# A change to a kernel

A Trainium2 kernel in raw Bass. Each change is traced through the code before it is run; then its result is given, and at the end why.

## The inputs

From the reference program:

~~~python
kernel_name = 'mk_gnn_preln_d1_gnn_r8_5a9f36'
_drawn_inputs = setup_inputs
def setup_inputs(seed: int=0):
    np.random.seed(seed)
    _w = jnp.asarray
    def _rec_inputs():
        import jax
        import jax.numpy as jnp
        _gk = jax.random.key(seed)
        x = -0.000202 + 1 * jax.random.normal(jax.random.fold_in(_gk, 1), (6250, 64), jnp.float32)
        src = jax.random.randint(jax.random.fold_in(_gk, 2), (200000,), 0, 6250, jnp.int32)
        dst = jax.random.randint(jax.random.fold_in(_gk, 3), (200000,), 0, 6250, jnp.int32)
        _o = jnp.argsort(dst, stable=True)
        src = src[_o]
        dst = dst[_o]
        return (x, src, dst)
    x, src, dst = _rec_inputs()
    def _L0_gnn_setup():
        import jax, jax.numpy as jnp
        import numpy as np
        N_NODES = 12500
        N_EDGES = 200000
        D = 64
        def _ngcf_conv(x, W1, W2, src, dst, n_nodes):
            ones = jnp.ones(src.shape[0], dtype=x.dtype)
            deg_out = jnp.clip(jax.ops.segment_sum(ones, src, num_segments=n_nodes), 1.0)
            deg_in = jnp.clip(jax.ops.segment_sum(ones, dst, num_segments=n_nodes), 1.0)
            norm = jax.lax.rsqrt(deg_out[src] * deg_in[dst])
            h_src = x[src]
            h_dst = x[dst]
            msg = (h_src @ W1 + h_src * h_dst @ W2) * norm[:, None]
            agg = jax.ops.segment_sum(msg, dst, num_segments=n_nodes)
            return x @ W1 + agg
        key = jax.random.key(seed)
        ks = jax.random.split(key, 8)
        s = 1.0 / np.sqrt(D)
        return {'x': jax.random.normal(ks[0], (N_NODES, D), dtype=jnp.float32), 'edge_src': jax.random.randint(ks[1], (N_EDGES,), 0, N_NODES, dtype=jnp.int32), 'edge_dst': jax.random.randint(ks[2], (N_EDGES,), 0, N_NODES, dtype=jnp.int32), 'W1_1': jax.random.normal(ks[3], (D, D), dtype=jnp.float32) * s, 'W2_1': jax.random.normal(ks[4], (D, D), dtype=jnp.float32) * s, 'W1_2': jax.random.normal(ks[5], (D, D), dtype=jnp.float32) * s, 'W2_2': jax.random.normal(ks[6], (D, D), dtype=jnp.float32) * s}
    _L0_gnn_all = _L0_gnn_setup()
    _L0_gnn_in = {k: v for k, v in _L0_gnn_all.items() if k in ('W1_1', 'W2_1', 'W1_2', 'W2_2')}
    del _L0_gnn_all
    return {'x': x, 'src': src, 'dst': dst, 'L0_gnn_W1_1': _L0_gnn_in['W1_1'], 'L0_gnn_W2_1': _L0_gnn_in['W2_1'], 'L0_gnn_W1_2': _L0_gnn_in['W1_2'], 'L0_gnn_W2_2': _L0_gnn_in['W2_2']}
def setup_inputs(seed=0):
    import zlib
    import numpy as np
    out = dict(_drawn_inputs(seed))
    spreads = {}
    factors = {}
    for name, (base, spread) in spreads.items():
        noise = np.random.default_rng([zlib.crc32(name.encode()), seed]).standard_normal(out[name].shape)
        drawn = base * np.exp(spread * noise) if base else spread * noise
        out[name] = jnp.asarray(drawn.astype(out[name].dtype))
    for name, factor in factors.items():
        out[name] = (out[name] * factor).astype(out[name].dtype)
    return out
~~~

## The kernel

This version passes the check below. Parts that the changes do not touch are left out, as marked.

~~~python
from contextlib import ExitStack
import concourse.bass as bass
from concourse import mybir
from concourse.alu_op_type import AluOpType as ALU
FP32 = mybir.dt.float32
BF16 = mybir.dt.bfloat16
FP16 = mybir.dt.float16
FP8 = mybir.dt.float8e4
FP8E5 = mybir.dt.float8e5
I32 = mybir.dt.int32
U32 = mybir.dt.uint32
I16 = mybir.dt.int16
# ... lines 13 to 15 left out
NODES, D, EDGES = 6250, 64, 200000
P, Q = 125, 50
BLOCKS = 49
WORDS = 16
PERWORD = 8
GROUPS = BLOCKS * WORDS
TILES, ROWS = 7, 112
PER_TILE = BLOCKS // TILES
SPAN = 384
STEPS = SPAN // 128
BSTEPS = WORDS * STEPS
GRAIN = 16
# ... lines 28 to 33 stand in the diff
SAVED_RING = 2
EARLY_TILES = 4
EPS = 1e-5
# ... lines 37 to 46 left out
USTEPS = BSTEPS // 2
UPT = 2 * PER_TILE
KEYLEN = GROUPS * STEPS * 2
STACKLEN = 2 * PER_TILE * SPAN
# ... lines 51 to 56 left out
class Chain:
    def __init__(self, eng, sem):
        self.eng, self.sem, self.n = eng, sem, 0
    def __call__(self, ins):
        self.n += 1
        ins.then_inc(self.sem, 1)
# ... lines 63 to 66 left out
def node_rows(dram, s, b0, b1):
    rows = 32
    if b1 == BLOCKS and b0 == BLOCKS - 1:
        rows = len(range(128 * b0 + s, NODES, 4))
    return bass.AP(dram.tensor, dram.offset + (128 * b0 + s) * D, [[4 * D, rows], [128 * D, b1 - b0], [1, D]]), rows
def gnn(nc, x, src, dst, w1_1, w2_1, w1_2, w2_2, out):
    weights = (w1_1, w2_1, w1_2, w2_2)
    with ExitStack() as ctx:
        flag = ctx.enter_context(nc.sbuf_tensor("flag", [1, 1], I32))
        with ExitStack() as c:
            fast_path(nc, c, x, src, dst, weights, out, flag)
        ok = nc.values_load(flag[0:1, 0:1], min_val=0, max_val=1)
        with nc.If(ok == 0):
            with ExitStack() as c:
                general_path(nc, general_start(nc, c, x, src, dst, weights, out))
def fast_path(nc, c, x, src, dst, weights, out, flag):
    def sb(name, shape, dt):
        return c.enter_context(nc.sbuf_tensor(name, shape, dt))
    def ps(name, shape, dt=FP32):
# ... lines 86 to 92 stand in the diff
    dst_main = dst.rearrange("(p c) -> p c", p=SROWS)
    words = sb("words", [128, BLOCKS, Q, WORDS], U16)
    x_sb = sb("x_sb", [128, BLOCKS, D], FP32)
# ... lines 96 to 101 left out
    work = sb("work", [128, 4 * SPAN], I32)
    p_rows = sb("p_rows_sb", [ROWS, SPAN], BF16)
    q_rows = sb("q_rows", [ROWS, SPAN], FP16)
    rows = sb("rows", [ROWS, 3, SPAN], FP16)
    select = sb("select", [96, WORDS * (Q - 1)], FP16)
    part_i = sb("part_i", [96, 1], I32)
    part_f = sb("part_f", [96, 1], FP32)
    word_no = sb("word_no", [96, WORDS], FP32)
    mask = sb("mask", [96, WORDS], FP32)
# ... lines 111 to 118 stand in the diff
    begin = sb("begin", [ROWS, TILES], FP32)
    begin_i = sb("begin_i", [ROWS, TILES], U32)
    ident = sb("ident", [128, 128], FP32)
    identb = sb("identb", [128, 128], BF16)
    iota_p = sb("iota_p", [128, 128], BF16)
    onesb = sb("onesb", [128, 1], BF16)
# ... lines 125 to 149 left out
    for t in range(TILES):
        at = t * 4 * SPAN if t < EARLY_TILES else (BLOCKS - 9 + 2 * (t - EARLY_TILES)) * Q * WORDS
        home = late if t < EARLY_TILES else flat_words
        fine.append(home[0:ROWS, at:at + 4 * SPAN].bitcast(I32).rearrange("p (k e) -> p k e", k=2))
    parts1 = late[:].rearrange("p (q c) -> p q c", c=PITCH)
# ... lines 155 to 165 stand in the diff
    of_v = words_late[0:96, 640:640 + 3 * (Q - 1)].rearrange("p (k v) -> p k v", k=3)
    parts0 = los_flat[:, 0:BLOCKS * PITCH].bitcast(FP16).rearrange("p (q c) -> p q c", c=PITCH)
    scaled = los_flat[:, 128 * 64:128 * 64 + 2 * BLOCKS * D].bitcast(FP32).rearrange("p (q f) -> p q f", f=D)
    keys = mixed[:, 0:KEYLEN].rearrange("p (s t) -> p s t", t=2)
    stack = mixed[:, KEYLEN:KEYLEN + STACKLEN].bitcast(FP16).rearrange("p (a j e) -> p a j e", a=2, j=PER_TILE)
    tiles = mixed[:, 0:Q * 128].bitcast(FP8).rearrange("p (a q c) -> p a q c", a=2, c=128)
    tile_words = mixed[:, 0:Q * 128].bitcast(I32).rearrange("p (a q c) -> p a q c", a=2, c=32)
    q_i = work[0:ROWS, 0:SPAN]
    p_i = work[0:ROWS, SPAN:2 * SPAN]
    place = work[0:ROWS, 2 * SPAN:3 * SPAN].bitcast(FP32)
# ... lines 176 to 178 left out
    g1 = [work_f[:, (4 + i) * D:(5 + i) * D] for i in range(2)]
    pair = [work_f[:, (6 + 2 * i) * D:(8 + 2 * i) * D].rearrange("p (k f) -> p k f", k=2) for i in range(2)]
    pair_t = [work_f[:, (10 + 2 * i) * D:(12 + 2 * i) * D] for i in range(2)]
    slab = [ps(f"slab{i}", [128, 512]) for i in range(2)]
    diff = [ps(f"diff{i}", [128, 2, 512]) for i in range(2)]
# ... lines 184 to 190 stand in the diff
    turn_z = [diff[1][:, i] for i in range(2)]
    t_ps = [turn_t, slab[0]]
    sum_ps = slab[1]
# ... lines 194 to 216 stand in the diff
    weights_ready = sem("weights_ready")
    words_copied = sem("words_copied")
    hist_added = sem("hist_added")
    turned = sem("turned")
# ... lines 221 to 224 left out
    dve_steps = sem("dve_steps")
# ... lines 226 to 260 left out
    BEGIN = {t: UPT * (t - 1) - 8 for t in range(2, TILES)}
    DECODE = {u0 + after: (t, step) for t, u0 in BEGIN.items() for step, after in enumerate((0, 1, 2, 8, 9))}
# ... lines 263 to 269 stand in the diff
    STD_AFTER, STD_BESIDE = 42, 25
    APPLY = 51
# ... lines 272 to 277 left out
    def pairs_beside(u):
        first = 3 * (u // 2) + 4
        return [m for m in ((first, first + 1) if u % 2 == 0 else (first + 2,)) if m < UNITS * STEPS // 2]
    with nc.Block() as block:
        @block.sync
        def _(sp):
            def load_x():
                sp.wait_ge(x_zeroed, 1)
                for s in range(4):
                    for b0, b1 in ((0, BLOCKS - 1), (BLOCKS - 1, BLOCKS)):
                        part, n = node_rows(x, s, b0, b1)
# ... lines 289 to 309 stand in the diff
                    sp.dma_start(stack[32 * k:32 * k + 16, t % 2],
                                 rtab[:, k].rearrange("(j i) e -> i j e", j=PER_TILE)).then_inc(stack_in, 16)
                if t == 1:
                    load_x()
            for b0, b1 in STORES:
                sp.wait_ge(y_ready, b1)
                for s in range(4):
                    part, n = node_rows(out, s, b0, b1)
                    sp.dma_start(part, x_sb[32 * s:32 * s + n, b0:b1]).then_inc(y_out, 16)
            sp.wait_ge(y_out, 16 * 4 * len(STORES))
# ... lines 320 to 325 stand in the diff
                           allow_small_or_imprecise_dtypes=True).then_inc(consts, 1)
            nc.gpsimd.iota(iota_p[:], [[1, 4], [4, 32]], base=0, channel_multiplier=0,
                           allow_small_or_imprecise_dtypes=True).then_inc(consts, 1)
            nc.gpsimd.iota(of_v[:, 1], [[1, Q - 1]], base=-MID, channel_multiplier=0,
                           allow_small_or_imprecise_dtypes=True).then_inc(consts, 1)
            nc.gpsimd.iota(part_i[:], [[0, 1]], base=0, channel_multiplier=1).then_inc(consts, 1)
            nc.gpsimd.iota(word_no[:], [[1, WORDS]], base=0, channel_multiplier=0,
                           allow_small_or_imprecise_dtypes=True).then_inc(consts, 1)
            nc.gpsimd.memset(identb[:], 0.0).then_inc(consts, 1)
            nc.gpsimd.memset(ident[:], 0.0).then_inc(consts, 1)
            pool.wait_ge(consts, 8)
            nc.gpsimd.affine_select(out=identb[:], in_=identb[:], compare_op=ALU.not_equal, fill=1.0,
# ... lines 338 to 354 stand in the diff
                both = saved[:, b % SAVED_RING]
                nc.gpsimd.tensor_tensor(out=hist[:], in0=hist[:], in1=both[:, :, 0:Q - 1].bitcast(I32),
                                        op=ALU.add).then_inc(hist_added, 1)
                low = both[:, :, Q - 1:COLS].bitcast(U16).rearrange("p i (w q k) -> p q i w k", w=8, k=2)
                nc.gpsimd.tensor_scalar(words[:, b, 0:Q - 1, :].rearrange("p q (i w) -> p q i w", i=2), low[:, :, :, :, 0],
                                        1.0, 0.0, ALU.mult, ALU.add).then_inc(words_copied, 1)
            p = Chain(pool, pool_steps)
# ... lines 362 to 368 stand in the diff
                    p(nc.gpsimd.tensor_scalar(q_rows[:], q_i, -float(MID), 1.0, ALU.add, ALU.mult))
                elif step == 2:
                    nc.gpsimd.tensor_scalar(place, targets, offset[:, t:t + 1], 2048.0, ALU.add,
                                            ALU.mult).then_inc(place_ready, 1)
                elif step == 3:
                    pool.wait_ge(exact_ready, t - 1)
                    p(nc.gpsimd.tensor_tensor(out=rows[:, 1], in0=q_rows[:], in1=rows[:, 0], op=ALU.mult))
                else:
                    nc.gpsimd.tensor_tensor(out=rows[:, 2], in0=q_rows[:], in1=rows[:, 1],
                                            op=ALU.mult).then_inc(rows_ready, 1)
            def moments(n):
# ... lines 380 to 384 left out
                elif n == 1:
                    p(nc.gpsimd.tensor_scalar(neg_mean[:], neg_mean[:], -0.5, 0.0, ALU.mult, ALU.add))
                    p(nc.gpsimd.tensor_tensor(out=spread[:, 0], in0=spread[:, 0], in1=spread[:, 0], op=ALU.mult))
                else:
                    p(nc.gpsimd.tensor_tensor(out=spread[:, 1], in0=stats[:, :, 2], in1=stats[:, :, 5], op=ALU.add))
                    p(nc.gpsimd.tensor_scalar(spread[:, 0], spread[:, 0], D / 4.0, 0.0, ALU.mult, ALU.add))
                    nc.gpsimd.tensor_tensor(out=var[:], in0=spread[:, 0], in1=spread[:, 1],
                                            op=ALU.add).then_inc(var_ready, 1)
            def apply_norm(step, i):
                qs = slice(i * PIECE, (i + 1) * PIECE)
                if step == 0:
                    p(nc.gpsimd.tensor_tensor(out=h[:, qs], in0=x_sb[:, qs],
                                              in1=neg_mean[:, qs].unsqueeze(2).to_broadcast([128, PIECE, D]), op=ALU.add))
                else:
# ... lines 399 to 410 stand in the diff
            pool.wait_ge(consts, 12)
            nc.gpsimd.memset(norms[0:D], 165.0).then_inc(consts, 1)
            pool.wait_ge(consts, 13)
# ... lines 414 to 427 stand in the diff
                    moments(MOMENTS[u])
                if u == APPLY:
# ... lines 430 to 433 left out
        def _(dve):
            v = Chain(dve, dve_steps)
            nc.vector.memset(stack[0:96], 0.0).then_inc(stack_zeroed, 1)
            nc.vector.memset(onesb[:], 1.0)
            v(nc.vector.memset(ones[:], 1.0))
            dve.wait_ge(consts, 8)
# ... lines 440 to 444 left out
            v(nc.vector.tensor_scalar(of_v[0:32, 2], of_v[0:32, 0], -1.0, 1.0, ALU.mult, ALU.add))
            v(nc.vector.tensor_scalar(of_v[32:64, 2], of_v[32:64, 1], 2.0, None, ALU.mult))
            v(nc.vector.memset(of_v[64:96, 2], -1.0))
            nc.vector.tensor_tensor(out=select[:].rearrange("p (w v) -> p w v", w=WORDS),
                                    in0=of_v[:, 2].unsqueeze(1).to_broadcast([96, WORDS, Q - 1]),
# ... lines 450 to 481 stand in the diff
                                               ALU.mult).then_inc(rows_ready, 1)
            def weigh(t):
# ... lines 484 to 490 stand in the diff
                steps = slice(b * BSTEPS, (b + 1) * BSTEPS)
                dve.wait_ge(keys_ready, b // PER_TILE + 1)
                if b >= LOS_RING:
                    dve.wait_ge(slab_ready, 2 * (b - LOS_RING + 1))
                key = keys[:, steps, :].unsqueeze(2).to_broadcast([128, BSTEPS, 64, 2])
                val = (iota_ps.rearrange("e (v t) -> e v t", t=2).unsqueeze(1)
# ... lines 497 to 508 left out
            def second_scale():
                dve.wait_ge(bound_ready, 1)
                nc.vector.tensor_reduce(out=bound[:], in_=bound_ps, axis=AX.X, op=ALU.max).then_inc(bound_read, 1)
# ... lines 512 to 515 left out
                v(nc.vector.tensor_scalar(scale1[:].bitcast(I32), power[:].bitcast(I32), -1.0, float(254 << 23),
                                          ALU.mult, ALU.add))
                v(nc.vector.tensor_scalar(scale1[:], scale1[:], 2.0 ** 14, None, ALU.mult))
                v(nc.vector.tensor_scalar(unscale1[:], power[:], 2.0 ** -14 / UNIT, None, ALU.mult))
            def unpack(n):
                if n >= 2:
                    dve.wait_ge(acc_ready, n - 1)
                packed = words[:, n % BLOCKS].rearrange("p q w -> p (q w)").bitcast(I32).rearrange(
                    "p (q w) -> p q w", w=WORDS // 2)
                for s in range(4):
                    to = tile_words[:, n % 2, :, 8 * s:8 * s + 8]
                    if s == 0:
                        ins = nc.vector.tensor_scalar(to, packed, 0x03030303, None, ALU.bitwise_and)
                    else:
# ... lines 530 to 541 stand in the diff
                    weigh(WEIGH_BESIDE[b])
                if b == FIRST_SCALE:
                    first_scale()
# ... lines 545 to 569 left out
            def low_piece(i):
                qs = slice(i * PIECE, (i + 1) * PIECE)
                dve.wait_ge(hi0_ready, i + 1)
                nc.vector.tensor_tensor(out=parts0[:, qs, D:2 * D], in0=scaled[:, qs], in1=parts0[:, qs, 0:D],
                                        op=ALU.subtract).then_inc(parts0_ready, 1)
# ... lines 575 to 582 left out
            def sums(n):
# ... lines 584 to 591 left out
                nc.vector.scalar_tensor_tensor(s_sum[a], acc[a][:, D:2 * D], unscale, s_hi[a],
                                               ALU.mult, ALU.add).then_inc(s_ready, 1)
# ... lines 594 to 600 left out
                nc.vector.scalar_tensor_tensor(pair[a][:, 0], h[:, b], root[:, b:b + 1], s_sum[a],
                                               ALU.mult, ALU.add).then_inc(pair_ready, 1)
# ... lines 603 to 606 left out
            def finish(n):
                b, a = n % BLOCKS, n % 2
                dve.wait_ge(z_ready, n + 1)
                if n < BLOCKS:
# ... lines 611 to 615 left out
                    nc.vector.tensor_tensor(out=parts1[:, b, D:2 * D], in0=g1[a], in1=parts1[:, b, 0:D],
                                            op=ALU.subtract).then_inc(parts1_ready, 1)
                else:
                    nc.vector.scalar_tensor_tensor(x_sb[:, b], turn_z[a][:, 0:D], rdi[:, b:b + 1], x_sb[:, b],
                                                   ALU.mult, ALU.add).then_inc(y_ready, 1)
            for n in range(POSITIONS + 1):
                if n > 0:
                    finish(n - 1)
                if n == BLOCKS:
                    dve.wait_ge(root_ready, BLOCKS)
                    nc.vector.tensor_reduce(out=totals[:, 1:2], in_=deg_in[:], axis=AX.X,
                                            op=ALU.add).then_inc(totals_ready, 1)
                if n == BLOCKS + 4:
                    dve.wait_ge(totals_summed, 1)
                    v(nc.vector.tensor_scalar(checks[:], sum_ps[0:1, 0:2], float(EDGES), None, ALU.is_equal))
                    v(nc.vector.tensor_tensor(out=flag[:], in0=checks[:, 0:1], in1=checks[:, 1:2], op=ALU.mult))
                if n < POSITIONS:
                    if n >= BLOCKS:
                        dve.wait_ge(z_used, min(n - BLOCKS + 1, BLOCKS))
                    sums(n)
                    if n + 2 < POSITIONS:
# ... lines 637 to 647 stand in the diff
                    pe.wait_ge(keys_ready, t)
                if t == 2:
                    pe.wait_ge(bound_read, 1)
                for j in range(STEPS):
                    ins = nc.tensor.matmul(turn_t[:, j * ROWS:(j + 1) * ROWS], p_rows[:, j * 128:(j + 1) * 128],
                                           identb[0:ROWS, 0:ROWS], start=True, stop=True)
                ins.then_inc(turned, 1)
            def weigh_hots(m):
                if m >= 2:
                    pe.wait_ge(weights_ready, m - 1)
                for bank, (u, k) in enumerate(slots(m)):
# ... lines 659 to 665 stand in the diff
                                           stack[0:80, t % 2, j, k * 128:(k + 1) * 128],
                                           select[0:80, i * HALF:(i + 1) * HALF], start=True, stop=True)
                ins.then_inc(diff_ready, 1)
            def products(u):
# ... lines 670 to 673 left out
                mine = slab[u % 2][:]
                for step in range(USTEPS):
                    group = step // STEPS
                    to = bass.AP(mine.tensor, mine.offset, [mine.ap[0], [(group + 1) * BLOCKS, 2], [1, BLOCKS]])
                    pairs = hots[:, u % HOT_RING, step].bitcast(FP8E5).rearrange("e (v k) -> e k v", k=2)
                    ins = nc.tensor.matmul(to, los[:, u // 2 % LOS_RING, u % 2 * USTEPS + step], pairs,
                                           start=(step == 0), stop=(step == USTEPS - 1), skip_group_check=True)
                ins.then_inc(slab_ready, 1)
# ... lines 682 to 688 stand in the diff
                    for m in pairs_beside(u):
# ... lines 690 to 695 stand in the diff
                    pe.wait_ge(wabs_ready, 1)
                    pe.wait_ge(consts, 14)
# ... lines 698 to 719 left out
            for n in range(POSITIONS):
# ... lines 721 to 727 left out
                for q in range(BLOCKS):
# ... lines 729 to 732 left out
                    ins = nc.tensor.matmul(acc[a][:, 0:width], tiles[:, a, q], parts[:, q, 0:width],
# ... lines 734 to 742 left out
                ins.then_inc(acc_ready, 1)
# ... lines 744 to 746 left out
        def _(act):
            def save_keys(t):
                act.wait_ge(turned, t + 1)
                to = keys[:, t * ROWS * STEPS:(t + 1) * ROWS * STEPS, :].rearrange("e (i j) d -> e j i d", j=STEPS)
                nc.scalar.activation(to, turn_t[:, 0:STEPS * ROWS].rearrange("e (j i) -> e j i", j=STEPS)
                                     .unsqueeze(3).to_broadcast([128, STEPS, ROWS, 2]), ACT.Copy).then_inc(keys_ready, 1)
            def save_weights(m):
# ... lines 754 to 757 left out
                to = hots[:, u % HOT_RING, k]
                step = ((u1 - u) * USTEPS + k1 - k) * BLOCKS
                nc.scalar.activation(bass.AP(to.tensor, to.offset, [to.ap[0], [step, 2], [STEPS * BLOCKS, 8], [1, BLOCKS]]),
                                     diff[m % 2][:, :, 0:HALF].rearrange("p i (g v) -> p i g v", v=BLOCKS),
                                     ACT.Relu, scale=BOTH / EDGE_UNIT).then_inc(weights_ready, 1)
            def save_words(u):
                act.wait_ge(slab_ready, u + 1)
                if u // 2 >= SAVED_RING:
                    act.wait_ge(words_copied, u // 2 - SAVED_RING + 1)
                    act.wait_ge(hist_added, u // 2 - SAVED_RING + 2)
# ... lines 768 to 773 stand in the diff
                for m in pairs_beside(u):
                    save_weights(m)
                if u in KEYS_AFTER:
                    save_keys(KEYS_AFTER[u])
                if u == STD_AFTER:
                    act.wait_ge(var_ready, 1)
                    act.wait_ge(consts, 14)
# ... lines 781 to 797 left out
            for n in range(POSITIONS + 1):
                if n:
                    save_t(n - 1)
                    if n - 1 < BLOCKS:
                        act.wait_ge(g1_ready, n)
                        nc.scalar.activation(parts1[:, n - 1, 0:D], g1[(n - 1) % 2], ACT.Copy).then_inc(hi1_ready, 1)
# ... lines 804 to 821 left out
def general_start(nc, c, x, src, dst, weights, out):
    kit = Kit()
    def sb(name, shape, dt, c=c):
        return c.enter_context(nc.sbuf_tensor(name, shape, dt))
    def ps(name, shape, c=c, dt=FP32):
        return c.enter_context(nc.psum_tensor(name, shape, dt))
    def sem(name, c=c):
        return c.enter_context(nc.semaphore(name))
    kit.sb, kit.ps, kit.sem = sb, ps, sem
    kit.src, kit.dst = src, dst
# ... lines 832 to 841 left out
    with ExitStack() as c1:
# ... lines 843 to 852 left out
        with nc.Block() as block:
            @block.sync
            def _(sp):
# ... lines 856 to 860 left out
            def _(pool):
                p = Chain(pool, pool_steps)
                p(nc.gpsimd.memset(ident[:], 0.0))
                p(nc.gpsimd.affine_select(out=ident[:], in_=ident[:], compare_op=ALU.not_equal, fill=1.0,
                                          base=0, pattern=[[-1, 128]], channel_multiplier=1))
            @block.vector
            def _(dve):
# ... lines 868 to 872 left out
                nc.vector.tensor_tensor(out=h[0:P], in0=h[0:P], in1=mean[:].unsqueeze(2).to_broadcast([P, Q, D]),
                                        op=ALU.add).then_inc(centred, 1)
                dve.wait_ge(squared, 1)
                v(nc.vector.tensor_reduce(out=var[:], in_=sq[:], axis=AX.X, op=ALU.add))
                nc.vector.tensor_scalar(var[:], var[:], 1.0 / D, EPS, ALU.mult, ALU.add).then_inc(var_ready, 1)
# ... lines 878 to 882 left out
            def _(pe):
                pe.wait_ge(loaded, 80)
            @block.scalar
            def _(act):
# ... lines 887 to 891 left out
def general_path(nc, kit):
    x_v, out_v, src, dst = kit.x_v, kit.out_v, kit.src, kit.dst
    sb, ps, sem, tally = kit.sb, kit.ps, kit.sem, kit.tally
    ident, ones, wt, h, rdo, rdi = kit.ident, kit.ones, kit.wt, kit.h, kit.rdo, kit.rdi
    TILES = EDGES // P
    gtab = nc.dram_tensor("g_table", [NODES, D], FP32, kind="Internal").ap()
    stab = nc.dram_tensor("s_table", [NODES + P, D], FP32, kind="Internal").ap()
    with ExitStack() as c:
# ... lines 900 to 914 left out
        rows = sb("e_rows", [P, D], FP32, c)
# ... lines 916 to 923 left out
        with ExitStack() as c1:
            pch = sem("e_pch", c1)
            with nc.Block() as block:
                @block.gpsimd
                def _(pool):
# ... lines 929 to 934 left out
                    p(nc.gpsimd.iota(spare[:], [[0, 1]], base=NODES, channel_multiplier=1,
                                     allow_small_or_imprecise_dtypes=True))
        def scatter(name, to, gather):
            with ExitStack() as c1:
# ... lines 939 to 949 left out
                PER_TILE = 48 if gather else 32
                with nc.Block() as block:
                    @block.sync
                    def _(sp):
# ... lines 954 to 958 left out
                        with sp.Fori(0, TILES) as t:
# ... lines 960 to 964 left out
                            if gather:
                                sp.dma_start(from_i[:], src.rearrange("(t p) -> t p", p=P)[bass.ds(t, 1), :]
                                             .rearrange("o p -> p o").bitcast(U32)).then_inc(indices, 16)
                        sp.wait_ge(tile_free, TILES + 1)
                        sp.dma_start(s[:].rearrange("p q f -> p (q f)"),
                                     stab[0:NODES].rearrange("(p q) f -> p (q f)", p=P)).then_inc(s_in, 16)
                        sp.wait_ge(s_in, 16)
                    @block.gpsimd
                    def _(pool):
                        pool.wait_ge(tables, 32 if gather else 16)
                        pool.sem_inc(tile_free, 1)
                        with pool.Fori(0, TILES) as t:
                            if gather:
                                wait_alone(pool, indices, t * PER_TILE + PER_TILE, tally)
                                nc.gpsimd.indirect_dma_start(
                                    out=rows[:], out_offset=None, in_=gtab,
                                    in_offset=bass.IndirectOffsetOnAxis(ap=from_i[:], axis=0)).then_inc(gathered, 16)
                            wait_alone(pool, put_ready, t + 1, tally)
                            wait_alone(pool, sums_ready, t + 1, tally)
                            nc.gpsimd.indirect_dma_start(
                                out=stab, out_offset=bass.IndirectOffsetOnAxis(ap=put[:], axis=0), in_=sums[:],
                                in_offset=None, compute_op=ALU.add).then_inc(scattered, 16)
# ... lines 987 to 989 left out
                    def _(dve):
                        with dve.Fori(0, TILES) as t:
                            wait_alone(dve, indices, t * PER_TILE + PER_TILE, tally)
# ... lines 993 to 1002 left out
                            nc.vector.tensor_tensor(out=gap[:], in0=spare[:], in1=to_f[:],
                                                    op=ALU.subtract).then_inc(index_steps, 1)
                            wait_alone(dve, index_steps, t * 4 + 4, tally)
                            nc.vector.scalar_tensor_tensor(put[:], gap[:], repeats[:], to_f[:], ALU.mult,
                                                           ALU.add).then_inc(put_ready, 1)
# ... lines 1008 to 1011 left out
                    def _(pe):
# ... lines 1013 to 1023 left out
        turned = sem("e_turned", c)
# ... lines 1025 to 1029 left out
        for n, (to, r) in enumerate(((src, rdo), (dst, rdi))):
            scatter(f"e_deg{n}", to, False)
            with nc.Block() as block:
                @block.vector
                def _(dve):
# ... lines 1035 to 1039 left out
                def _(act):
                    act.wait_ge(clipped, n + 1)
                    nc.scalar.activation(r[0:P], r[0:P], ACT.Sqrt).then_inc(rooted, 1)
        for layer in range(2):
            with nc.Block() as block:
                @block.vector
                def _(dve):
# ... lines 1047 to 1050 left out
            with ExitStack() as c1:
# ... lines 1052 to 1054 left out
                with nc.Block() as block:
                    @block.vector
                    def _(dve):
                        with dve.Fori(0, Q) as q:
# ... lines 1059 to 1068 left out
                            nc.vector.tensor_tensor(out=zo[:], in0=z_ps[:, 0:D], in1=zt[:],
                                                    op=ALU.add).then_inc(zo_ready, 1)
# ... lines 1071 to 1074 left out
                        if layer == 1:
                            dve.wait_ge(x_in, 16)
                            nc.vector.tensor_tensor(out=h[0:P], in0=h[0:P], in1=g[:], op=ALU.add).then_inc(y_ready, 1)
                    @block.tensor
                    def _(pe):
                        with pe.Fori(0, Q) as q:
                            wait_alone(pe, tri_ready, q + layer * Q + 1, tally)
                            for k in range(3):
                                last = nc.tensor.transpose(tri_ps[:, k * P:(k + 1) * P], tri[:, k], ident[0:P, 0:P])
                            last.then_inc(turned, 1)
# ... lines 1085 to 1091 left out
                    def _(act):
# ... lines 1093 to 1097 left out
                    def _(sp):
# ... lines 1099 to 1122 left out
~~~

## The check

Each version is built for the chip and then run in the instruction-level simulator with its race detector on. The run must end, and the outputs must be finite and agree with the reference within bounds. A version can fail by a data race, a semaphore race, a deadlock, NaN or inf, wrong values, a read of memory that it has not written, or a refusal by the build. The simulator fills memory that was never written with NaN and refuses most reads of bytes that still belong to an earlier tile. The race detector takes semaphore waits and drains, with what follows from them, as order. Queue order serves between TensorE's matmuls and transposes, except in the row-tile case below; on another engine it does not order a compute instruction's write after an earlier compute instruction's read, whatever the distance. It also counts as data races, when nothing orders them, two engines on one PSUM bank and 32-partition quadrant, reads included; two matmuls from different row tiles of one tiling mode into one bank and quadrant; and two Pool instructions in which different Q7 cores both read or both write the same 16 partitions, the cores being counted from each operand's start partition. A wait on an engine's compute instruction covers its earlier compute instructions. Most reads of SBUF or PSUM bytes last written under another tensor's name are refused, padding included.

## Change 1, to the kernel above

~~~diff
--- before.py
+++ after.py
@@ -28,6 +28,7 @@
 ROWLEN = 1600
 SROWS = EDGES // ROWLEN
 SAMPLES = ROWLEN // GRAIN
+WINDOW = SAMPLES + 1
 LASTBEGIN = (EDGES - SPAN) // GRAIN
 LOS_RING = 3
 HOT_RING = 4
@@ -86,7 +87,6 @@
         return c.enter_context(nc.psum_tensor(name, shape, dt))
     def sem(name):
         return c.enter_context(nc.semaphore(name))
-    stab = nc.dram_tensor("samples", [SROWS, SAMPLES], I32, kind="Internal").ap()
     rtab = nc.dram_tensor("rows_table", [ROWS, 3, SPAN], FP16, kind="Internal").ap()
     src_rows = src.rearrange("(r e) -> r e", e=GRAIN)
     dst_rows = dst.rearrange("(r e) -> r e", e=GRAIN)
@@ -111,8 +111,8 @@
     hist = sb("hist", [128, 2, Q - 1], I32)
     degrees = sb("degrees", [128, Q - 1], I32)
     last = sb("last", [SROWS, 1], FP32)
-    row_f = sb("row_f", [ROWS, TILES], FP32)
-    row_i = sb("row_i", [ROWS, TILES], U32)
+    prev = sb("prev", [SROWS, 1], FP32)
+    prev_i = sb("prev_i", [SROWS, GRAIN], I32)
     group0 = sb("group0", [ROWS, TILES], FP32)
     offset = sb("offset", [ROWS, TILES], FP32)
     before = sb("before", [ROWS, TILES], FP32)
@@ -155,11 +155,11 @@
     los_flat = los[:].rearrange("p a s c -> p (a s c)")
     los_1, los_2 = los_flat[:, BSTEPS * 128:2 * BSTEPS * 128], los_flat[:, 2 * BSTEPS * 128:]
     dst_i = los_2[0:SROWS, 0:2 * ROWLEN].bitcast(I32)
-    later = los_2[0:SROWS, 2 * ROWLEN:2 * ROWLEN + GROUPS]
-    first = los_2[0:SROWS, 2 * ROWLEN + GROUPS:2 * ROWLEN + 3 * GROUPS].bitcast(FP32)
-    window = los_1[0:ROWS, 0:2 * TILES * SAMPLES].bitcast(I32).rearrange("p (t e) -> p t e", t=TILES)
-    samples = los_1[0:SROWS, 2 * TILES * SAMPLES:2 * (TILES + 1) * SAMPLES].bitcast(I32)
-    junk = los_1[0:ROWS, 2 * (TILES + 1) * SAMPLES:(3 * TILES + 2) * SAMPLES].rearrange("p (t e) -> p t e", t=TILES)
+    chosen = los_1[0:SROWS, 0:2 * GROUPS].bitcast(FP32)
+    later = los_1[0:SROWS, 2 * GROUPS:3 * GROUPS]
+    first = los_2[0:SROWS, 2 * ROWLEN:2 * ROWLEN + 2 * GROUPS].bitcast(FP32)
+    samples = los_1[0:SROWS, 3 * GROUPS:3 * GROUPS + 2 * WINDOW].bitcast(FP32)
+    junk = los_1[0:ROWS, 3 * GROUPS + 2 * WINDOW:3 * GROUPS + 2 * WINDOW + TILES * SAMPLES].rearrange("p (t e) -> p t e", t=TILES)
     words_late = flat_words[:, (BLOCKS - 3) * Q * WORDS:].bitcast(FP32)
     wabs = words_late[:, 448:512]
     norms = words_late[:, 512:640]
@@ -184,7 +184,9 @@
     turn_t = ps("turn_t", [128, 512])
     iota_bank = ps("iota_bank", [128, 512])
     bound_ps = turn_t[:, 3 * 128:3 * 128 + D]
-    row_ps = diff[1][:, 1, 0:TILES]
+    windows = [diff[1][0:ROWS, 1, 0:WINDOW].unsqueeze(1),
+               diff[0][0:ROWS, 0, 0:5 * WINDOW].rearrange("p (t e) -> p t e", e=WINDOW),
+               diff[0][0:ROWS, 1, 0:WINDOW].unsqueeze(1)]
     iota_pairs = iota_bank[:, 0:64]
     iota_ps = iota_pairs.bitcast(BF16)
     acc = [diff[0][:, i] for i in range(2)]
@@ -194,23 +196,24 @@
     dst_in = sem("dst_in")
     consts = sem("consts")
     samples_ready = sem("samples_ready")
-    samples_out = sem("samples_out")
+    rows_numbered = sem("rows_numbered")
+    prev_set = sem("prev_set")
+    prev_in = sem("prev_in")
     w_in = sem("w_in")
     x_zeroed = sem("x_zeroed")
     x_in = sem("x_in")
-    later_ready = sem("later_ready")
-    rows_counted = sem("rows_counted")
-    row_ready = sem("row_ready")
-    window_in = [sem(f"window_in{i}") for i in range(2)]
+    chosen_ready = sem("chosen_ready")
+    window_ready = sem("window_ready")
     begin_ready = sem("begin_ready")
-    fine_in = [sem(f"fine_in{t}") for t in range(TILES)]
+    fine_in = [[sem(f"fine_in{t}_{k}") for k in range(2)] for t in range(TILES)]
     p_saved = sem("p_saved")
     place_ready = sem("place_ready")
     exact_ready = sem("exact_ready")
     rows_ready = sem("rows_ready")
     rows_out = sem("rows_out")
     stack_zeroed = sem("stack_zeroed")
-    first_in = [sem(f"first_in{j}") for j in range(PER_TILE)]
+    first_in = [sem(f"first_in{j}") for j in range(2)]
+    rest_in = sem("rest_in")
     stack_in = sem("stack_in")
     select_ready = sem("select_ready")
     diff_ready = sem("diff_ready")
@@ -263,7 +266,6 @@
     WEIGH_BESIDE = {u0 // 2 + 5: t for t, u0 in BEGIN.items()}
     TURN_AFTER = {3: 1, **{u0 + 9: t for t, u0 in BEGIN.items()}}
     KEYS_AFTER = {4: 1, **{u0 + 10: t for t, u0 in BEGIN.items()}}
-    FETCH_AFTER = {u0 - 6 + 2 * k: (t, k) for t, u0 in BEGIN.items() for k in range(2)}
     FIRST_SCALE, BOUND, SECOND_SCALE = 5, 12, 8
     STATS, PER_BLOCK = 11, 5
     MOMENTS = {38: 0, 39: 1, 40: 2}
@@ -289,21 +291,31 @@
                         sp.dma_start(x_sb[32 * s:32 * s + n, b0:b1], part).then_inc(x_in, 16)
             sp.dma_start(dst_i[0:120], dst_main[0:120]).then_inc(dst_in, 16)
             sp.dma_start(dst_i[120:SROWS], dst_main[120:SROWS]).then_inc(dst_in, 16)
-            sp.wait_ge(samples_ready, 1)
-            sp.dma_start(stab[0:120], samples[0:120]).then_inc(samples_out, 16)
-            sp.dma_start(stab[120:SROWS], samples[120:SROWS]).then_inc(samples_out, 16)
+            sp.wait_ge(prev_set, 1)
+            sp.dma_start(prev_i[1:SROWS], bass.AP(dst.tensor, dst.offset + ROWLEN - GRAIN,
+                                                  [[ROWLEN, SROWS - 1], [1, GRAIN]])).then_inc(prev_in, 16)
             for layer in range(2):
                 for k in range(2):
                     sp.dma_start(wt[k * D:(k + 1) * D, layer], weights[2 * layer + k]).then_inc(w_in, 16)
             sp.wait_ge(stack_zeroed, 1)
             sp.wait_ge(rows_ready, 1)
-            for j in range(PER_TILE):
+            for j in range(2):
                 for k in range(3):
-                    sp.dma_start(stack[32 * k:32 * k + 16, 0, j], rows[16 * j:16 * j + 16, k]).then_inc(first_in[j], 16)
+                    if (j, k) != (0, 1):
+                        sp.dma_start(stack[32 * k:32 * k + 16, 0, j], rows[16 * j:16 * j + 16, k]).then_inc(first_in[j], 16)
+            sp.dma_start(rtab[32:ROWS], rows[32:ROWS]).then_inc(rows_out, 16)
+            sp.wait_ge(rows_out, 16)
+            for k in range(3):
+                sp.dma_start(stack[32 * k:32 * k + 16, 0, 2:PER_TILE],
+                             rtab[32:ROWS, k].rearrange("(j i) e -> i j e", i=16)).then_inc(rest_in, 16)
             for t in range(1, TILES):
                 sp.wait_ge(rows_ready, t + 1)
+                if t == 1:
+                    sp.wait_ge(rest_in, 48)
+                else:
+                    sp.wait_ge(stack_in, 48 * (t - 1))
                 sp.dma_start(rtab, rows[:]).then_inc(rows_out, 16)
-                sp.wait_ge(rows_out, 16 * t)
+                sp.wait_ge(rows_out, 16 * (t + 1))
                 if t >= 2:
                     sp.wait_ge(diff_ready, STEPS * PER_TILE * (t - 1))
                 for k in range(3):
@@ -320,6 +332,9 @@
             sp.wait_ge(w_in, 64)
         @block.gpsimd
         def _(pool):
+            nc.gpsimd.memset(prev_i[:], -1).then_inc(prev_set, 1)
+            nc.gpsimd.iota(samples[:, SAMPLES:WINDOW], [[0, 1]], base=0, channel_multiplier=SAMPLES,
+                           allow_small_or_imprecise_dtypes=True).then_inc(rows_numbered, 1)
             nc.gpsimd.iota(first, [[PERWORD, GROUPS]], base=0, channel_multiplier=0,
                            allow_small_or_imprecise_dtypes=True).then_inc(consts, 1)
             nc.gpsimd.iota(group0[:], [[PERWORD * ROWS, TILES]], base=0, channel_multiplier=PERWORD,
@@ -338,17 +353,10 @@
                                     base=0, pattern=[[-1, 128]], channel_multiplier=1).then_inc(consts, 1)
             nc.gpsimd.memset(hist[:].bitcast(FP32), -(2.0 ** -53)).then_inc(hist_added, 1)
             nc.gpsimd.memset(words[:, :, Q - 1:Q, :], 0).then_inc(consts, 1)
-            pool.wait_ge(row_ready, 1)
-            pool.wait_ge(samples_out, 32)
-            def find_window(t):
-                nc.gpsimd.indirect_dma_start(
-                    out=window[:, t, :], out_offset=None, in_=stab,
-                    in_offset=bass.IndirectOffsetOnAxis(ap=row_i[:, t:t + 1], axis=0)).then_inc(
-                        window_in[min(t, 1)], 16)
             def fetch(t, k):
                 nc.gpsimd.indirect_dma_start(
                     out=fine[t][:, k], out_offset=None, in_=(src_rows, dst_rows)[k],
-                    in_offset=bass.IndirectOffsetOnAxis(ap=begin_i[:, t:t + 1], axis=0)).then_inc(fine_in[t], 16)
+                    in_offset=bass.IndirectOffsetOnAxis(ap=begin_i[:, t:t + 1], axis=0)).then_inc(fine_in[t][k], 16)
             def keep_words(b):
                 pool.wait_ge(slab_saved, 2 * b + 2)
                 pool.wait_ge(hist_added, b + 1)
@@ -362,7 +370,8 @@
             def decode(t, step):
                 sources, targets = fine[t][:, 0], fine[t][:, 1]
                 if step == 0:
-                    pool.wait_ge(fine_in[t], 32)
+                    for k in range(2):
+                        pool.wait_ge(fine_in[t][k], 16)
                     pool.wait_ge(rows_ready, t)
                     p(nc.gpsimd.tensor_scalar(q_i, sources, -63.5, 1.0 / 128, ALU.add, ALU.mult))
                 elif step == 1:
@@ -399,12 +408,14 @@
                     nc.gpsimd.tensor_tensor(out=h[:, qs], in0=h[:, qs],
                                             in1=rstd[:, qs].unsqueeze(2).to_broadcast([128, PIECE, D]),
                                             op=ALU.mult).then_inc(normed, 1)
-            find_window(0)
+            pool.wait_ge(consts, 10)
             pool.wait_ge(begin_ready, 1)
             for k in range(2):
                 fetch(0, k)
+            pool.wait_ge(begin_ready, 2)
             for t in range(1, TILES):
-                find_window(t)
+                for k in range(2):
+                    fetch(t, k)
             nc.gpsimd.affine_select(out=ident[:], in_=ident[:], compare_op=ALU.not_equal, fill=1.0,
                                     base=0, pattern=[[-1, 128]], channel_multiplier=1).then_inc(consts, 1)
             nc.gpsimd.memset(eps[:], EPS).then_inc(consts, 1)
@@ -414,14 +425,9 @@
             nc.gpsimd.memset(norms[D:128], 1254.0).then_inc(consts, 1)
             pool.wait_ge(consts, 14)
             nc.gpsimd.memset(x_sb[:, BLOCKS - 1:BLOCKS], 0.0).then_inc(x_zeroed, 1)
-            pool.wait_ge(begin_ready, 2)
-            for k in range(2):
-                fetch(1, k)
             for u in range(UNITS):
                 if u % 2 == 1:
                     keep_words(u // 2)
-                if u in FETCH_AFTER:
-                    fetch(*FETCH_AFTER[u])
                 if u in DECODE:
                     decode(*DECODE[u])
                 if u in MOMENTS:
@@ -450,32 +456,42 @@
                                     in1=mask[:].unsqueeze(2).to_broadcast([96, WORDS, Q - 1]),
                                     op=ALU.mult).then_inc(select_ready, 1)
             dve.wait_ge(dst_in, 32)
-            nc.vector.tensor_copy(samples, dst_i[:, GRAIN - 1:ROWLEN:GRAIN]).then_inc(samples_ready, 1)
+            nc.vector.tensor_copy(samples[:, 0:SAMPLES], dst_i[:, GRAIN - 1:ROWLEN:GRAIN]).then_inc(samples_ready, 1)
             v(nc.vector.tensor_copy(last[:], dst_i[:, ROWLEN - 1:ROWLEN]))
-            nc.vector.tensor_scalar(later, first, last[:, 0:1], None, ALU.is_gt).then_inc(later_ready, 1)
+            dve.wait_ge(prev_in, 16)
+            v(nc.vector.tensor_copy(prev[:], prev_i[:, GRAIN - 1:GRAIN]))
+            def choose_rows(g0, g1):
+                v(nc.vector.tensor_scalar(later[:, g0:g1], first[:, g0:g1], last[:, 0:1], None, ALU.is_gt))
+                nc.vector.scalar_tensor_tensor(chosen[:, g0:g1], first[:, g0:g1], prev[:, 0:1], later[:, g0:g1],
+                                               ALU.is_gt, ALU.subtract).then_inc(chosen_ready, 1)
+            def find_begin(part):
+                t0, t1 = ((0, 1), (1, TILES))[part]
+                dve.wait_ge(window_ready, part + 1)
+                for t in range(t0, t1):
+                    mine = windows[0][:, 0] if t == 0 else windows[1][:, t - 1] if t < 6 else windows[2][:, 0]
+                    v(nc.vector.tensor_scalar(junk[:, t], mine[:, 0:SAMPLES], group0[:, t:t + 1], None,
+                                              ALU.is_lt, ALU.add, accum_out=before[:, t:t + 1]))
+                for t0, t1, mine in (((0, 1, windows[0]),), ((1, 6, windows[1]), (6, TILES, windows[2])))[part]:
+                    v(nc.vector.tensor_tensor(out=begin[:, t0:t1], in0=before[:, t0:t1], in1=mine[:, :, SAMPLES], op=ALU.add))
+                t0, t1 = ((0, 1), (1, TILES))[part]
+                nc.vector.tensor_scalar(begin_i[:, t0:t1], begin[:, t0:t1], float(LASTBEGIN), 0.0, ALU.min,
+                                        ALU.max).then_inc(begin_ready, 1)
+            choose_rows(0, ROWS)
+            choose_rows(ROWS, GROUPS)
             v(nc.vector.tensor_scalar(offset[:], group0[:], -1.0, 1.0, ALU.mult, ALU.add))
-            dve.wait_ge(rows_counted, 1)
-            v(nc.vector.tensor_scalar(row_f[:], row_ps[0:ROWS, 0:TILES], float(SROWS - 1), None, ALU.min))
-            nc.vector.tensor_copy(row_i[:], row_f[:]).then_inc(row_ready, 1)
-            def find_begin(t0, t1):
-                dve.wait_ge(window_in[min(t0, 1)], 16 * (t1 - t0))
-                for t in range(t0, t1):
-                    v(nc.vector.tensor_scalar(junk[:, t], window[:, t], group0[:, t:t + 1], None,
-                                              ALU.is_lt, ALU.add, accum_out=before[:, t:t + 1]))
-                v(nc.vector.scalar_tensor_tensor(begin[:, t0:t1], row_f[:, t0:t1], float(SAMPLES), before[:, t0:t1],
-                                                 ALU.mult, ALU.add))
-                nc.vector.tensor_scalar(begin_i[:, t0:t1], begin[:, t0:t1], float(LASTBEGIN), None,
-                                        ALU.min).then_inc(begin_ready, 1)
             def decode_early(t):
                 sources, targets = fine[t][:, 0], fine[t][:, 1]
-                dve.wait_ge(fine_in[t], 32)
+                dve.wait_ge(fine_in[t][0], 16)
                 if t == 1:
                     dve.wait_ge(turned, 1)
-                    for j in range(PER_TILE):
-                        dve.wait_ge(first_in[j], 48)
                 v(nc.vector.tensor_scalar(q_i, sources, -63.5, 1.0 / 128, ALU.add, ALU.mult))
                 nc.vector.scalar_tensor_tensor(p_rows[:], q_i, -128.0, sources, ALU.mult, ALU.add).then_inc(p_saved, 1)
+                dve.wait_ge(fine_in[t][1], 16)
                 v(nc.vector.tensor_scalar(place, targets, offset[:, t:t + 1], 2048.0, ALU.add, ALU.mult))
+                if t == 1:
+                    dve.wait_ge(rows_out, 16)
+                    for j in range(2):
+                        dve.wait_ge(first_in[j], 48)
                 v(nc.vector.scalar_tensor_tensor(rows[:, 0].bitcast(U16), place, 8 * 2048.0, place, ALU.is_le, ALU.mult))
                 v(nc.vector.scalar_tensor_tensor(rows[:, 1], q_i, -float(MID), rows[:, 0], ALU.add, ALU.mult))
                 nc.vector.scalar_tensor_tensor(rows[:, 2], q_i, -float(MID), rows[:, 1], ALU.add,
@@ -484,7 +500,7 @@
                 dve.wait_ge(place_ready, t - 1)
                 dve.wait_ge(turned, t)
                 nc.vector.scalar_tensor_tensor(p_rows[:], q_i, -128.0, fine[t][:, 0], ALU.mult, ALU.add).then_inc(p_saved, 1)
-                dve.wait_ge(rows_out, 16 * (t - 1))
+                dve.wait_ge(rows_out, 16 * t)
                 nc.vector.scalar_tensor_tensor(rows[:, 0].bitcast(U16), place, 8 * 2048.0, place, ALU.is_le,
                                                ALU.mult).then_inc(exact_ready, 1)
             def low_hots(b):
@@ -530,12 +546,11 @@
                         ins = nc.vector.tensor_scalar(to, packed, 2 * s, 0x03030303, ALU.logical_shift_right,
                                                       ALU.bitwise_and)
                 ins.then_inc(tile_ready, 1)
-            find_begin(0, 1)
+            find_begin(0)
+            find_begin(1)
             decode_early(0)
             for b in range(BLOCKS):
                 low_hots(b)
-                if b == 0:
-                    find_begin(1, TILES)
                 if b == 2:
                     decode_early(1)
                 if b in WEIGH_BESIDE:
@@ -637,11 +652,15 @@
                         unpack(n + 2)
         @block.tensor
         def _(pe):
-            pe.wait_ge(later_ready, 1)
+            pe.wait_ge(samples_ready, 1)
+            pe.wait_ge(rows_numbered, 1)
             for t in range(TILES):
-                ins = nc.tensor.matmul(row_ps[0:ROWS, t:t + 1], later[:, t * ROWS:(t + 1) * ROWS], onesb[0:SROWS],
-                                       start=True, stop=True)
-            ins.then_inc(rows_counted, 1)
+                if t < 2:
+                    pe.wait_ge(chosen_ready, t + 1)
+                to = windows[0][:, 0] if t == 0 else windows[1][:, t - 1] if t < 6 else windows[2][:, 0]
+                ins = nc.tensor.matmul(to, chosen[:, t * ROWS:(t + 1) * ROWS], samples, start=True, stop=True)
+                if t in (0, TILES - 1):
+                    ins.then_inc(window_ready, 1)
             def turn(t):
                 pe.wait_ge(p_saved, t + 1)
                 if t:
@@ -659,7 +678,7 @@
                     i, t, j = u % 2, u // UPT, u // 2 % PER_TILE
                     if i == 0 and k == 0:
                         if t == 0:
-                            pe.wait_ge(first_in[j], 48)
+                            pe.wait_ge(first_in[j] if j < 2 else rest_in, 48)
                         else:
                             pe.wait_ge(stack_in, 48 * t)
                     ins = nc.tensor.matmul(diff[m % 2][:, bank, 0:HALF],
@@ -682,7 +701,8 @@
             pe.wait_ge(consts, 9)
             turn(0)
             pe.wait_ge(select_ready, 1)
-            for m in range(4):
+            pe.wait_ge(begin_ready, 2)
+            for m in range(3):
                 weigh_hots(m)
             for u in range(UNITS):
                 if u > 0:
@@ -690,6 +710,7 @@
                         weigh_hots(m)
                 products(u)
                 if u == 0:
+                    weigh_hots(3)
                     for m in pairs_beside(u):
                         weigh_hots(m)
                 if u == BOUND:
@@ -768,6 +789,9 @@
                 nc.scalar.activation(saved[:, u // 2 % SAVED_RING, u % 2], slab[u % 2][:, 0:COLS], ACT.Copy,
                                      bias=MAGIC).then_inc(slab_saved, 1)
             save_keys(0)
+            act.wait_ge(stack_zeroed, 1)
+            act.wait_ge(rows_ready, 1)
+            act.dma_start(stack[32:48, 0, 0], rows[0:16, 1]).then_inc(first_in[0], 16)
             for m in range(4):
                 save_weights(m)
             for u in range(UNITS):
~~~

### Trace

1. Hunks in order.
 - Constants: `WINDOW` = 101.
 - DRAM `samples` removed. `row_f`/`row_i` replaced by `prev` [125,1] and `prev_i` [125,16].
 - Views in `los_1`/`los_2`: `chosen`, `later`, `samples`, `junk`. PSUM `windows` lie in `diff[1]` bank 1 and `diff[0]` banks 0 and 1.
 - Semaphores: `rows_numbered`, `prev_set`, `prev_in`, `chosen_ready`, `window_ready`, split `fine_in`, two `first_in`, `rest_in`. `FETCH_AFTER` removed.
 - SP: load of `prev_i`; tile 0's stack goes partly through `rtab`; new waits.
 - Pool: memset, iota; all fetches early.
 - DVE: `choose_rows`, new `find_begin`, waits moved in `decode_early`, `find_begin(1)` moved ahead of the loop.
 - PE: window matmuls, `begin_ready` wait, `rest_in`, `weigh_hots(3)` after `products(0)`. ACT: one DMA into `first_in[0]`.

2. Views. `los_1` has 48*128 = 6144 two-byte elements. `chosen` 0..1568, `later` 1568..2352, `samples` 2352..2554 (byte 4704, a multiple of 4), `junk` 2554..3254. All disjoint and inside. In `los_2`, `dst_i` ends at 3200 and `first` at 4768. Windows: 5*101 = 505 fp32 fit a 512-column bank. Closed by the sums.

3. Row choice. The new `prev_i` source starts at 1600-16 with step 1600, so row r, column 15 is dst[1600r-1]; row 0 keeps -1 from `memset(prev_i[:], -1)`. `chosen` = (first > prev) - (first > last). With sorted dst this is 1 in the first row whose last is >= first. Group 0: 0 > -1 gives 1, and `later` is 0. Rows already passed give 1-1 = 0, rows beyond give 0-0. The matmul therefore copies that row's 100 samples and 100*row. Adding `before` gives the grain number.

4. What if no row qualifies? Groups 782 and 783 have first = 6256 and 6264, above the largest node 6249. `chosen` is zero there, the window is zero, `before` = 100, `begin` = 100. Edges from 1600 are fetched, with dst near 50. `place` = (50-6255)*2048 is negative, passes `is_le`, and goes to U16. The old code also produced negative places in these groups, (6249-6255)*2048, so a result of 0 for negatives is what the format depends on. The size differs but the sign does not. Values stay as before.

5. Window producers. `samples[:, 100]` is written by the Pool iota (`rows_numbered`), columns 0..99 by DVE (`samples_ready`), and PE waits on both. `chosen_ready` 1 gates t=0, 2 gates t=1..6. `window_ready` becomes 1 at t=0 and 2 at t=6. DVE reads `diff[1]` bank 1 while PE writes `diff[0]`: different banks. `start=True` on five column ranges of one bank clears bits and not data, as the Trainium skill's PSUM page says, and nothing accumulates. `weigh_hots(0)` rewrites `diff[0]` after `pe.wait_ge(begin_ready, 2)`, signalled after all window reads. `low_hots(1)` overwrites `los_1` only after `window_ready` 2 and the chained waits of `find_begin(1)`. Closed.

6. DVE operands. `begin` adds an SBUF input and one PSUM input, which is within the one-PSUM-input rule. `prev_in` 16 follows `prev_set`, so row 0 is covered as well. Do the hidden lines of `Chain` wait? Its use throughout (`later` feeding `chosen`) only makes sense if `v(...)` waits on its own step; taken so.

7. Pool. consts counts 8, then 9 for `identb`, 10 for the memset of `words`; `pool.wait_ge(consts, 10)` orders that memset before fetches into `flat_words`. fine[6] starts at block 44 and spans 1536 of 1600 elements, below `words_late` at block 46. `keep_words` reaches block 40 late. The split `fine_in` is awaited at 16 each. Closed.

8. Stack for tile 0. `first_in[0]`: SP gives k=0 and 2, ACT k=1, total 48, and waits are for the full 48. `rest_in` gets 48. `rtab[32:112]` is 5*16 rows, matching `2:PER_TILE`. `rows_out` is 16 after the first copy, then 16*(t+1). At t=1 the `rest_in` wait protects `rtab`, at t=2 `stack_in` 48 does. `weigh(t)` waits `16 * t`, which includes tile t-1's copy. Closed.

9. PE/ACT order. ACT runs `save_weights(0..3)`; PE does m=0,1,2, then `products(0)`, then m=3. Unit 0 uses slots 0..2, hence m=0 and 1, and units 0 and 1 together need at most m=2. The wait in `products` is left out, but its data need no m=3. `save_weights(3)` waits for m=3 while `products(0)` needs no later ACT work. No cycle in the printed lines.

10. `decode_early`, by hand. Trip t=0:
 - v writes `q_i`;
 - `p_rows` then `p_saved` 1;
 - v writes `place`; v writes `rows[:, 0]`; v writes `rows[:, 1]`;
 - last, `scalar_tensor_tensor(rows[:, 2], q_i, ...)` reads `q_i` and signals only `rows_ready` 1, with no chained wait.
 Trip t=1 (after `low_hots(2)`):
 - `dve.wait_ge(fine_in[t][0], 16)`, `dve.wait_ge(turned, 1)`;
 - `v(nc.vector.tensor_scalar(q_i, sources, ...))` writes `q_i`, the same `work[0:112, 0:384]`.
 Does anything order t=0's last read of `q_i` before this write?

11. Testing each wait between them. `turned` 1 comes from PE's `turn(0)`, which waited on `p_saved` 1, issued before the `rows[:, 2]` instruction. `fine_in[1][0]` comes from a Pool fetch gated by `begin_ready` 2, signalled before `decode_early(0)`. `low_hots(0..2)` wait on `keys_ready` 1, made by `save_keys(0)` after `turned` 1 and ahead of ACT's new `act.wait_ge(rows_ready, 1)`. The `slab_ready` wait starts at b=3. None covers the read.

12. The old code had at least two covers: `find_begin(1, TILES)` at b==0 with chained waits after `decode_early(0)`, and the `first_in[j]` 48 waits ahead of the `q_i` write (SP issued those DMAs after `rows_ready` 1). The first moved before `decode_early(0)`. The second now stands after `place`, so it comes after the `q_i` write. It still protects `rows`. The chained wait of the `q_i` write itself comes after that write.

13. By the check's rule, DVE queue order does not order a write after an earlier read, whatever the distance. The tail of `low_hots` (lines 497 to 508) is left out; its shown part is one compare whose result signals another semaphore, and only an unseen wait that covers the read, or a drain, there would close this. The other writes at t=1 hold: `p_rows` is covered by `turned` 1, and `place`'s reader, the chained `rows[:, 0]` instruction, is covered. Neither closes the `q_i` pair.

14. Weighing: row arithmetic, PSUM banks, the stack counts and progress all close. One fault remains: the write of `q_i` in `decode_early(1)` against the read of `q_i` by the last instruction of `decode_early(0)`. It does not depend on timing, since no printed wait lies on the path. The forecast is a reported data race on `work`, with values otherwise expected to be right.

Verdict before the run: it fails with a data race (chance of passing: 23 in 100).

### Result

The version failed with a data race.

~~~text
RaceCondition: Single-core race (core 0)
WRITE(work) without proper synchronization with prior op READ(work) which is DVE instruction #38, but this WRITE is only synchronized with DVE instructions through #37.
Prior Instruction I-594 : DVE TensorScalarPtr wait:S[dve_steps]>=28 out=[dt.float16@rows_set+768:[[1152, 112], [1, 384]]] in=[dt.int32@work_set:[[1536, 112], [1, 384]], -24, dt.float16@rows_set+384:[[1152, 112], [1, 384]]] op0=AluOpType.add reverse0=False op1=AluOpType.mult reverse1=False apply_transpose=False is_tensor_scalar_addr=False is_scalar_tensor_tensor=True is_tensor_tensor_scan=False negate_second_output=False  update:S[rows_ready]++1
Current Instruction I-603 : DVE TensorScalarPtr wait:S[turned]>=1 out=[dt.int32@work_set:[[1536, 112], [1, 384]]] in=[dt.int32@late_set+768:[[3185, 112], [1, 384]], -63.5, 0.0078125] op0=AluOpType.add reverse0=False op1=AluOpType.mult reverse1=False apply_transpose=False is_tensor_scalar_addr=False is_scalar_tensor_tensor=False is_tensor_tensor_scan=False negate_second_output=False  update:S[dve_steps]++1
~~~

## Trying a fix

Step 12 found this. I-594, DVE instruction #38, is tile 0's `rows[:, 2]` read of `q_i`; I-603 is tile 1's `q_i` write, ordered only through #37. The repair must wait on #38's own signal, `rows_ready` 1, before that write.

~~~diff
--- before.py
+++ after.py
@@ -484,4 +484,5 @@
                 dve.wait_ge(fine_in[t][0], 16)
                 if t == 1:
+                    dve.wait_ge(rows_ready, 1)
                     dve.wait_ge(turned, 1)
                 v(nc.vector.tensor_scalar(q_i, sources, -63.5, 1.0 / 128, ALU.add, ALU.mult))
~~~

The wait on `rows_ready` 1 completes the old read before `q_i` is rewritten. That count was signalled by DVE itself earlier, so no cycle arises, and the second `rows_ready` increment comes after this wait. The late `first_in` and `rows_out` waits still protect `rows`. The remaining risk is a later fault that the stop at I-603 hid, in the stack, the reordered products or the wide negative places; the printed counts for these agree. Chance of passing: 85 in 100.

The patched version passed the check.

The run confirms that the added wait removes the reported race and that no second fault hid behind it; the patched version was not run on a chip. The patch cures the fault, since `rows_ready` 1 is the old read's own completion. The moved `find_begin(1)` and the lowered `first_in` waits stay. The repair did not have to wait on #38's own signal, as the try says: a wait on a later DVE instruction, or one that follows from `rows_ready` 1, would cover the read as well, as the covers of the old code named in step 12 did.

## Why change 1 failed

The deciding rule is the check's: on DVE, queue order does not order a write after an earlier read, so a wait that covers the last reader's completion, or an explicit drain between the two, has to come before the write: the wait on its own signal, on that of a later DVE compute instruction, or on one that follows from them. Before the change, `find_begin(1, TILES)` and the `first_in[j]` waits ahead of the `q_i` write gave that order.

On a chip harm is unlikely (not run). The Trainium skill's VectorE page measured that one intervening DVE op removes the stale read-after-write hazard, and three `low_hots` calls lie between. The pair here is a write after a read, and the instructions of `low_hots` are in left-out lines, so this is an inference.

The trace in hindsight. Steps 10 to 12 decided it and hold: step 10 named the exact pair, step 11 eliminated each printed wait, and step 12 named two lost covers.

Step 6 took the wait inside `Chain` from its use, since part of that class is left out. Step 9 left the wait in `products` unseen. Step 13 left the end of `low_hots` open. It is wrong that the shown part is one compare that signals another semaphore: the printed lines are waits and operand views, and the instruction with its signal is left out. The message settles step 13's doubt, for it shows that no unseen wait there covers the read. The patched version's pass settles step 9's doubt about progress and supports steps 3 to 8, whose changed lines it keeps, though no run tested those hunks one by one.

To carry over. When a change moves waits or a chained block past a use of a scratch buffer on an engine other than TensorE, find the last reader of that buffer. Check that a wait which covers its completion, through its own signal, that of a later compute instruction on its engine, or one that follows from them, or an explicit drain of that engine after the reader, still precedes the next write.
